# A change to a kernel

A Trainium2 kernel in raw Bass. Each change is traced through the code before it is run; then its result is given, and at the end why.

## The inputs

From the reference program:

~~~python
kernel_name = 'mk_metaformer_d2_conv_nchw256_r2_0f2673'
~~~

The reference program's inputs, by name, type and shape:

~~~text
x: float32 [2, 128, 48, 48]
L0_conv_qkv_w: float32 [384]
L0_conv_qkv_b: float32 [384]
L0_conv_out_w: float32 [128, 128]
L0_conv_pos_table: float32 [225, 8]
L0_ffn_router_w: float32 [8, 128]
L0_ffn_w1: float32 [8, 128, 128]
L0_ffn_b1: float32 [8, 128]
L0_ffn_w2: float32 [8, 128, 128]
L0_ffn_b2: float32 [8, 128]
L1_conv_W1: float32 [1, 1, 9, 1, 1]
L1_conv_W2: float32 [32, 1, 9, 9]
L1_conv_conv1_w: float32 [32, 128]
L1_conv_conv1_b: float32 [32]
L1_conv_conv2_w: float32 [128, 32]
L1_conv_conv2_b: float32 [128]
L1_conv_gn1_g: float32 [32]
L1_conv_gn1_b: float32 [32]
L1_conv_gnm_g: float32 [32]
L1_conv_gnm_b: float32 [32]
L1_conv_gn2_g: float32 [128]
L1_conv_gn2_b: float32 [128]
L1_ffn_gate_w: float32 [128, 16]
L1_ffn_gate_b: float32 [16]
L1_ffn_w1: float32 [16, 128, 256]
L1_ffn_w2: float32 [16, 128, 256]
L1_ffn_w3: float32 [16, 256, 128]
~~~

## The kernel

This version passes the check below. Parts that the changes do not touch are left out, as marked.

~~~python
import concourse.bass as bass
from concourse import mybir
from contextlib import ExitStack
def metaformer_program(nc, x_tok, params, consts, pos_bias, out_wT, conv1_wT, conv2_wT, w2_rows, w1_conv,
                       router_wT, gate_wT, gate_b, moe0_w1, moe0_w2, moe0_b1, moe0_b2, moe1_w12, moe1_w3, out):
    fp32 = mybir.dt.float32
    i32 = mybir.dt.int32
    ALU = mybir.AluOpType
    ACT = mybir.ActivationFunctionType
    AX = mybir.AxisListType.X
    ds = bass.ds
    P = 128
    NB = 2
    IMG = 48
    NT = IMG * IMG
    TT = NT // P
    HEADS, HD, WS, WK = 8, 16, 4, 8
    NW = IMG // WS
    HW_ = NW // 2
    STEPS = 2 * NW
    Q = WS * WS
    KEYS = WK * WK
    GRID = NW + 1
    GROW = GRID * Q
    TG = 3
    NG = TT // TG
    EX = (8, 16)
    RING = 4
    GW = 1
    BITS = 4
    J = -(-((2 * NT + (P - 1) * EX[1]) // P) // RING) * RING
    WORDS = J // RING
    EMAX = max(EX)
# ... lines 34 to 40 left out
    KX, KA = 9, 3
    names = {}
    ctx = ExitStack()
    with ctx:
        def sb(name, shape, dt=fp32):
            return ctx.enter_context(nc.sbuf_tensor(name, shape, dt))
        def S(name):
            if name not in names:
                names[name] = ctx.enter_context(nc.semaphore(name))
            return names[name]
# ... lines 51 to 54 left out
        comb_dram = [nc.dram_tensor(f"combine{b}", (NG * ROWS, P), fp32).ap() for b in range(NB)]
        XT = [sb(f"residual{b}", [P, TT, P]) for b in range(NB)]
        TN = [sb(f"normed{b}", [P, TT, P]) for b in range(NB)]
        QY = [sb(f"qy{b}", [P, NT]) for b in range(NB)]
        big = sb("padded_or_w12", [P, EX[1] * 512 + 4 * RING * P])
        KG = [big[:, b * GRID * GROW:(b + 1) * GRID * GROW].rearrange("p (y n) -> p y n", n=GROW) for b in range(NB)]
# ... lines 61 to 76 left out
        gath = sb("gathered_or_att", [P, 2 * TT * P])
        G = [gath[:, k * TT * P:(k + 1) * TT * P].rearrange("p (t c) -> p t c", c=P) for k in range(2)]
# ... lines 79 to 84 left out
        OS = [att2[:, (2 + h) * W:(3 + h) * W].rearrange("p (a h w q) -> p a h w q", a=2, h=2, q=Q) for h in range(2)]
        TOEP = sb("toeplitz", [P, KA * KX, P])
        CON = sb("consts", [P, 5 * P + HEADS // 2 + 2 + 32 + 7 * 32 + EMAX + J + TT + RING])
        IDN, TRI, ONE, G2, G8 = (CON[:, k * P:(k + 1) * P] for k in range(5))
        o = 5 * P
        HM, PAR, I32, DJ = CON[:, o:o + 4], CON[:, o + 4:o + 6], CON[:, o + 6:o + 38], CON[:, o + 38:o + 38 + 224]
        o += 38 + 224
        REV, JI, T128 = CON[:, o:o + EMAX], CON[:, o + EMAX:o + EMAX + J], CON[:, o + EMAX + J:o + EMAX + J + TT]
        o += EMAX + J + TT
        POW = CON[:, o:o + RING]
        PRM = sb("params", [P, 16])
        (QW, QB, KW, KB, VW, VB, C1B, N1G, N1B, NMG, NMB, C2B, N2G, N2B) = (PRM[:, k:k + 1] for k in range(14))
# ... lines 97 to 102 left out
        W2R = sb("conv_rows", [P, 12, KX])
        W1C = sb("conv_chan", [P, 9])
        BAND = sb("band", [P, 32])
        BND = sb("band_term", [P, 32])
# ... lines 107 to 111 left out
        STT = [sb(f"ln_stats{b}", [P, TT, 6]) for b in range(NB)]
        LNV = [sb(f"ln_values{k}", [P, 7, TT]) for k in range(2)]
        RT = sb("route", [P, 6, EMAX * TT])
        RS = sb("route_small", [P, 8, EMAX])
        RV = sb("route_rows", [P, 4, TT])
# ... lines 117 to 119 left out
        COMB = sb("combine", [P, NG, EX[0], TG])
        POS = [sb(f"slot{b}", [P, 2, TT], i32) for b in range(NB)]
        GATE = [sb(f"gate{b}", [P, 2, TT]) for b in range(NB)]
        o = 0
        def carve(n, width):
            nonlocal o
            views = [att2[:, o + k * width:o + (k + 1) * width] for k in range(n)]
            o += n * width
# ... lines 128 to 132 left out
        CMT = [a.rearrange("p (g n) -> p g n", n=P) for a in carve(NB, NG * P)]
# ... lines 134 to 136 left out
        XG, YG = ([big[:, o + (2 * k + h) * RING * P:o + (2 * k + h + 1) * RING * P].rearrange("p (r c) -> p r c", c=P)
                   for h in range(2)] for k in range(2))
        XS, YS = ([g[h][:, r, :] for h in range(2) for r in range(RING)] for g in (XG, YG))
# ... lines 140 to 142 left out
        def of_step(a, wy, hf):
            return a[:, :].rearrange("p (r w h q) -> p r w h q", w=HW_, h=2, q=Q)[:, wy, :, hf, :]
        def attend(step, n):
            def at(k):
                b, s = divmod(n - k, STEPS)
                return (n - k, b, s // 2) if 0 <= b < NB else None
            step(n % 2, at)
        block = ctx.enter_context(nc.Block())
        def groups(kind, *where):
            return [(kind, *where, g) for g in range(NG)]
        def every(start, step, pieces):
            return [(start + int(k * step), piece) for k, piece in enumerate(pieces)]
        def taps(b, first, last):
            return [("XT", b, m, min(m + 3, last)) for m in range(first, last, 3)]
        def normed(*ln):
            return [("LN", *ln), ("SQ", *ln), ("LV", *ln), *groups("LT", *ln)]
        def choice(l, b, first, last):
            return [("RC", l, b, k) for k in range(first, last)]
        def routing(l, b):
            return [*normed("LR", l, b), *groups("RT", l, b), ("LG", l, b), ("RC", l, b, 0), ("RE", l, b)]
        def beside(kind, first, last, pieces):
            marks = {}
            for n, piece in pieces:
                marks.setdefault(n, []).append(piece)
            assert all(first <= n < last for n in marks)
            for n in range(first, last):
# ... lines 169 to 186 stand in the diff
            (33, ("RX", 1)), *every(28, 4, groups("AN", "LR", 0, 1))])
        order += [("LN", "XL", 0)]
        order += beside("D", half + DLAG, DN + DLAG, [
            (52, ("SQ", "XL", 0)), (52, ("LV", "XL", 0)), *every(53, 1, groups("LT", "XL", 0)), *every(54, 1, groups("XG", 0)),
            *every(56, 2, groups("AN", "XL", 0)), (61, ("XC", 0)), (62, ("XCE", 0)), (62, ("GN", "XC", 0)), (65, ("GS", "XC", 0)), (67, ("GQ", "XC", 0)),
            (69, ("XCH", 0)), *every(71, 1, taps(0, 0, 54)), (89, ("GN", "XM", 0)), (91, ("GS", "XM", 0)), (93, ("GQ", "XM", 0)), (95, ("XMH", 0)),
            *every(96, 1, [("XU", 0, n) for n in range(4)])])
        order += [*normed("XL", 1), *[("XU", 0, n) for n in range(4, 8)], ("GN", "XU", 0), *groups("XG", 1), ("GS", "XU", 0), ("GQ", "XU", 0),
                  ("XC", 1), ("XCE", 1), ("GN", "XC", 1), ("GS", "XC", 1), ("GQ", "XC", 1), ("XCH", 1), *groups("XUH", 0),
                  *taps(1, 0, 9), *groups("XZ", 0), *groups("AN", "XL", 1), *taps(1, 9, 24), *routing(1, 0), *taps(1, 24, 54),
                  *choice(1, 0, 1, 6), ("GN", "XM", 1), ("GS", "XM", 1), ("RP", 0), ("GQ", "XM", 1), ("XMH", 1), ("RS", 0),
                  *[("XU", 1, n) for n in range(8)], ("GN", "XU", 1), ("GS", "XU", 1), ("GQ", "XU", 1), *groups("XUH", 1), *groups("XZ", 1),
                  *routing(1, 1), *choice(1, 1, 1, 6), ("RP", 1), ("RS", 1),
                  *[("M", b) for b in range(NB)], *[("F", b) for b in range(NB)]]
        group_no = {ph: k for k, ph in enumerate(ph for ph in order if ph[0] in ("LNA", "YA", "RT", "LG", "RX", "XG", "XZ"))}
        lns = [ph[1:] for ph in order if ph[0] == "LN"]
        gns = [ph[1:] for ph in order if ph[0] == "GN"]
        normed_by = {"LNA": ("LNA",), "XG": ("XL",), "RT": ("LR",)}
# ... lines 205 to 213 stand in the diff
            return ln[0] in ("LNA", "LR", "XL") and not (g % 2 == 0 and tuple(ln) in (("LNA", 0), ("LNA", 1), ("XL", 1), ("LR", 1, 0), ("LR", 1, 1)))
        lt_of = {k: [ph[1:] for ph in order if ph[0] == "LT" and on_act(*ph[1:]) == k] for k in (False, True)}
        def ln_set(ln):
            return LNV[lns.index(ln) % 2]
        def ln_wait(eng, *ph):
            k = on_act(*ph)
            eng.wait_ge(S("ln_done_act" if k else "ln_done_dve"), lt_of[k].index(ph) + 1)
        def ln_wait_all(eng, *ln):
            for k in (False, True):
                mine = [g for g in range(NG) if on_act(*ln, g) == k]
                if mine:
                    ln_wait(eng, *ln, mine[-1])
        def t_bank(n):
            return banks[t_banks[n]]
        def t_wait_full(eng, n):
            eng.wait_ge(S("t_full"), n + 1)
        def t_wait_read(eng, n):
            eng.wait_ge(S(f"t_read{t_banks[n]}"), t_turn[n] + 1)
        def t_wait_bank(eng, n):
            if t_turn[n]:
                eng.wait_ge(S(f"t_read{t_banks[n]}"), t_turn[n])
            if n >= behind_attention:
                eng.wait_ge(S("attn_y"), NB * NW)
        def t_wait_all_read(eng, *ph):
            last = [group_no[(*ph, g)] for g in range(NG)]
            for k in sorted({t_banks[n] for n in last}):
                t_wait_read(eng, max(n for n in last if t_banks[n] == k))
        def t_read(ins, n):
            ins.then_inc(S(f"t_read{t_banks[n]}"), 1)
        def normed_group(pe, *ph):
            kind, *where, b, g = ph
            ln_wait(pe, *normed_by[kind], *where, b, g)
            pe_group(pe, group_no[ph], [TN[b][:, g * TG + k, :] for k in range(TG)])
        def pe_group(pe, n, srcs):
            t_wait_bank(pe, n)
            for k, a in enumerate(srcs):
                ins = nc.tensor.transpose(t_bank(n)[:, k * P:(k + 1) * P], a, IDN)
# ... lines 251 to 255 left out
        def gn_cols(ph):
            name, b = ph
            return banks[{"XC": C1, "XM": TAP, "XU": UP}[name][b][0]][:, DG:DG + 2]
# ... lines 259 to 263 left out
        def gather_part(t):
            return t // TG if t < TT - 1 else NG
        def run(**phases):
            for name, *where in order:
                if name in phases:
                    phases[name](*where)
        def tile_groups(eng, b, step, lag, experts=True):
            E = EX[1]
# ... lines 272 to 289 left out
            n = J // RING
            turns = (n - 2) // 2
            group(0, 0, 0, first=True)
            group(1, 1, 1)
            with eng.Fori(1, turns + 1) as turn:
                for h in range(2):
                    group(turn * 2 + h, h, turn * 2 + h)
            for q in range(2 * turns + 2, n):
                group(q, q % 2, q)
            group(n, n % 2, None, last=True)
# ... lines 300 to 306 stand in the diff
                    sp.dma_start(BIAS[:, :], pos_bias).then_inc(S("consts_in"), 16)
                    sp.dma_start(OWT[:, :], out_wT).then_inc(S("consts_in"), 16)
            for dst, src in ((C1W, conv1_wT), (C2W, conv2_wT), (W1C, w1_conv), (RW[0], router_wT), (RW[1], gate_wT), (GB, gate_b)):
                sp.dma_start(dst[:, :], src).then_inc(S("small_in"), 16)
            sp.dma_start(W2R[:, :, :], w2_rows).then_inc(S("small_in"), 16)
            sp.dma_start(W1E[:, :, :], moe0_w1).then_inc(S("moe0_in"), 16)
            sp.dma_start(W2E[:, :, :], moe0_w2).then_inc(S("moe0_in"), 16)
            sp.dma_start(B1C[:, :], moe0_b1).then_inc(S("moe0_in"), 16)
            sp.dma_start(B2D[:, :], moe0_b2).then_inc(S("moe0_in"), 16)
            sp.dma_start(W3[:, :, :, :], moe1_w3).then_inc(S("moe1_in"), 16)
            def grid(b):
                return xv_dram[b].rearrange("(y x n) c -> y x n c", y=GRID, x=GRID)
            def windows_out(b):
                ln_wait_all(sp, "LNA", b)
                two = grid(b)[0:NW].rearrange("(g two) x n c -> two g x n c", two=2)
                tn = TN[b][:, :, :].rearrange("p (g k) c -> p k g c", k=TG)
                for k, half, x0, p0, p1 in ((0, 0, 0, 0, P), (1, 0, 8, 0, P // 2), (1, 1, 0, P // 2, P), (2, 1, 4, 0, P)):
                    dst = two[half][:, x0:x0 + (p1 - p0) // Q].rearrange("g x n c -> (x n) g c")
                    sp.dma_start(dst, tn[p0:p1, k]).then_inc(S(f"window_rows{b}"), 16)
            def window_right(b):
                v = grid(b)
                sp.wait_ge(S(f"window_rows{b}"), 64)
                right = v[0:NW].rearrange("y x (a e) c -> x y a e c", e=WS)
                for e in range(WS):
                    sp.dma_start(right[NW][:, :, e], right[NW - 1][:, :, WS - 1]).then_inc(S(f"window_right{b}"), 16)
            def window_bottom(b):
                sp.wait_ge(S(f"window_right{b}"), 16 * WS)
                rows = xv_dram[b].rearrange("(y x a f) c -> y x a (f c)", y=GRID, x=GRID, a=WS)
                sp.dma_start(rows[NW], rows[NW - 1][:, WS - 1:WS].broadcast_to([GRID, WS, WS * P])).then_inc(S(f"window_bottom{b}"), 16)
            def values(n):
                b, s = divmod(n, STEPS)
# ... lines 338 to 340 left out
                if s == STEPS - 2:
# ... lines 342 to 344 left out
                for yb in range(2):
                    src = grid(b)[row + yb][hf:hf + NW].rearrange("(n w x) q c -> w (x q) n c", w=2, x=2)
                    for wl in range(2):
                        p0 = KEYS * wl + 2 * Q * yb
                        sp.dma_start(VT[n % 4][p0:p0 + 2 * Q], src[wl]).then_inc(S(f"v_in{n % 4}"), 16)
# ... lines 350 to 353 left out
            def combine_rows(b):
                t_wait_read(sp, group_no[("RX", b)])
                sp.dma_start(comb_dram[b][0:P, :], CMS[:, 0:P]).then_inc(S(f"comb_stored{b}"), 16)
                sp.dma_start(comb_dram[b][P:NG * ROWS, :], CMS[0:NG * ROWS - P, P:2 * P]).then_inc(S(f"comb_stored{b}"), 16)
                sp.wait_ge(S(f"comb_stored{b}"), 32)
                sp.dma_start(CMT[b][0:ROWS, :, :], comb_dram[b].rearrange("(g r) p -> r g p", r=ROWS)).then_inc(S(f"comb_rows{b}"), 16)
            def gates(k):
                b, q = divmod(k, 2 * NG)
                if k >= 3:
                    sp.wait_ge(S("gated"), 4 * (k - 2))
                rows = comb_dram[b][q * 4 * TG:(q + 1) * 4 * TG, :].rearrange("r p -> (r p)")
                sp.dma_start(GB_[k % 3].rearrange("p e n -> p (e n)"), rows.unsqueeze(0).broadcast_to([P, 4 * DG])).then_inc(S(f"gates{k % 3}"), 16)
            def moe(b):
                n = J // RING
                ys = ys_dram[b].rearrange("(q r p) c -> q p r c", p=P, r=RING)
                def load(q, h, b=b):
# ... lines 370 to 372 left out
                    elif b:
# ... lines 374 to 378 left out
                def load_first(b):
                    sp.wait_ge(S(f"scattered{b}"), 16 * 2 * TT)
# ... lines 381 to 389 left out
                for q in range(2 * turns, n):
                    if q + 2 < n:
                        load(q + 2, q % 2)
                    elif q == n - 1 and b == 0:
# ... lines 394 to 397 left out
            for n in range(NB * STEPS):
# ... lines 399 to 408 left out
            sp.wait_ge(S("probs"), NB * STEPS)
            gates(0)
            sp.wait_ge(S("p_transposed"), NB * STEPS)
            gates(1)
            sp.wait_ge(S("weighed"), NB * STEPS)
            gates(2)
            sp.wait_ge(S("attn_y"), NB * NW)
            sp.wait_ge(S("scores"), NB * STEPS)
            for k in range(3, 4 * NG):
# ... lines 418 to 421 left out
                if k == 2 * NG - 1:
# ... lines 423 to 426 left out
            moe(0)
            moe(1)
            for b in range(NB):
                for g in range(NG):
                    sp.wait_ge(S("out_ready"), b * NG + g + 1)
                    sp.dma_start(out[b, :, g * TG:(g + 1) * TG, :], XT[b][:, g * TG:(g + 1) * TG, :]).then_inc(S("out_stored"), 16)
            sp.wait_ge(S("out_stored"), 16 * NB * NG)
        @block.gpsimd
        def _(pool):
# ... lines 436 to 459 stand in the diff
                out_ = QBD[n % 4].rearrange("p w (h q) -> p w h q", q=Q)
                nc.gpsimd.tensor_tensor(out_, of_step(QY[b], row, n % 2).unsqueeze(2).broadcast_to([P, HW_, HEADS // 2, Q]),
                                        HM.unsqueeze(1).unsqueeze(3).broadcast_to([P, HW_, HEADS // 2, Q]),
                                        ALU.mult).then_inc(S("qbd"), 1)
            def shift(n):
                hf = n % 2
                pool.wait_ge(S("maxed"), n + 1)
                sb_ = SB_[hf].rearrange("p (w k) -> p w k", k=KEYS)
                nc.gpsimd.tensor_tensor(sb_, sb_, MXS[:, hf, :].unsqueeze(2).broadcast_to([P, HW_, KEYS]), ALU.subtract).then_inc(S("shifted"), 1)
            def norm(n):
# ... lines 470 to 475 left out
                nc.gpsimd.tensor_tensor(pn, pe_, RRC[:, hf, :].unsqueeze(2).broadcast_to([P, HW_, KEYS]), ALU.mult).then_inc(S("probs"), 1)
            def att(hf, at):
# ... lines 478 to 486 left out
            def add_normed(*ph):
                *ln, g = ph
                b, tiles = ln[-1], slice(g * TG, (g + 1) * TG)
                ln_wait(pool, *ph)
                nc.gpsimd.tensor_tensor(XT[b][:, tiles, :], XT[b][:, tiles, :], TN[b][:, tiles, :], ALU.add).then_inc(S(f"normed_added{b}"), 1)
            def dense(n):
                if n < DN:
# ... lines 494 to 497 left out
                    nc.gpsimd.tensor_tensor(HB[n % DRING], HB[n % DRING], GB_[k % 3][:, n % 4, :], ALU.mult).then_inc(S("gated"), 1)
            def pad(b):
# ... lines 500 to 502 left out
            def scatter(b):
                pool.wait_ge(S(f"routed{b}"), 1)
                pool.wait_ge(S(f"sorted_zero{b}"), 16 * (J // RING))
                for t in range(TT):
                    for k in range(2):
                        nc.gpsimd.indirect_dma_start(xs_dram[b], bass.IndirectOffsetOnAxis(ap=POS[b][:, k, t:t + 1], axis=0),
                                                     TN[b][:, t, :], None).then_inc(S(f"scattered{b}"), 16)
            def gather(b):
                for h in range(2):
                    pool.wait_ge(S(f"ys_out{h}"), 16 * (b + 1) * through_buffer(h))
                if b == 0:
                    pool.wait_ge(S("gated"), DN)
                for t in range(TT):
                    if b and t % TG == 0:
                        pool.wait_ge(S("out_ready"), t // TG + 1)
                    for k in range(2):
# ... lines 519 to 530 stand in the diff
                if n >= 2:
                    pe.wait_ge(S("biased"), n - 1)
                for w in range(HW_):
                    k0 = (2 * w + hf) * Q
                    for m in (slice(0, P // 2), slice(P // 2, P)):
                        ins = nc.tensor.matmul(banks[2 + hf][m, w * KEYS:(w + 1) * KEYS], QBD[n % 4][m, w, :],
                                               KG[b][m, row:row + 2, k0:k0 + 2 * Q], start=True, stop=True)
                ins.then_inc(S("scores"), 1)
            def transposes(n):
                hf = n % 2
# ... lines 541 to 558 left out
            def project(n, b, row):
                r = row + b * NW
# ... lines 561 to 563 left out
                for a in range(2):
                    ins = nc.tensor.matmul(banks[1][:, 0:NW * Q], OWP[:, a, :], OS[row % 2][:, a].rearrange("p h w q -> p (h w q)"),
                                           start=(a == 0), stop=(a == 1))
                ins.then_inc(S("projected"), 1)
            def att(hf, at):
# ... lines 569 to 578 left out
            def attended(b, g):
                pe.wait_ge(S("attn_y"), b * NW + 2 * g + 2)
                pe_group(pe, group_no[("YA", b, g)], [QY[b][:, (g * TG + k) * P:(g * TG + k + 1) * P] for k in range(TG)])
            def logits(l, b):
                E, n = EX[l], group_no[("LG", l, b)]
                if l == 0 and b == 0:
                    pe.wait_ge(S("small_in"), 16 * 7)
                t_wait_all_read(pe, "RT", l, b)
                t_wait_bank(pe, n)
                for t in range(TT):
                    ins = nc.tensor.matmul(t_bank(n)[:, t * E:(t + 1) * E], CM[b][:, t * P:(t + 1) * P], RW[l][:, :], start=True, stop=True)
                ins.then_inc(S("t_full"), 1)
            def comb_rows(b):
# ... lines 592 to 595 left out
                nc.tensor.transpose(t_bank(n)[:, 0:P], c[:, 0:P], IDN)
                nc.tensor.transpose(t_bank(n)[0:NG * ROWS - P, P:2 * P], c[:, P:NG * ROWS], IDN).then_inc(S("t_full"), 1)
            def dense(n):
                def hid(n):
                    b, m = divmod(n, NG * EX[0])
                    g, e = divmod(m, EX[0])
                    if n == 0:
                        pe.wait_ge(S("moe0_in"), 64)
                        pe.wait_ge(S("biased"), NB * STEPS)
                    if e == 0:
                        t_wait_read(pe, group_no[("RT", 0, b, g)])
# ... lines 607 to 610 left out
                def ym(n):
                    gg, e = divmod(n, EX[0])
                    b, g = divmod(gg, NG)
                    acc = banks[YBANK[gg % 2]]
                    pe.wait_ge(S("gated"), n + 1)
                    if e == 0:
                        if g == 0:
                            pe.wait_ge(S(f"comb_rows{b}"), 16)
                            pe.wait_ge(S("pt_out"), NB * STEPS)
# ... lines 620 to 622 left out
                    for t in range(TG):
                        ins = nc.tensor.matmul(acc[:, t * P:(t + 1) * P], HB[n % DRING][:, t * P:(t + 1) * P], W2E[:, e, :],
                                               start=False, stop=(e == EX[0] - 1 and t == TG - 1))
# ... lines 626 to 630 left out
            def route_b(b):
                E = EX[1]
                pe.wait_ge(S("chosen"), b + 1)
                nc.tensor.matmul(banks[6][:, 0:TT * E], TRI, RT[:, 5, 0:TT * E], start=True, stop=True)
                nc.tensor.matmul(banks[7][:, 0:TT * E], ONE, RT[:, 5, 0:TT * E], start=True, stop=True).then_inc(S("prefix"), 1)
            def moe(b):
                if b == 0:
                    pe.wait_ge(S("moe1_in"), 16 * (1 + EX[1] // 2))
                    for k in range(NB):
                        t_wait_all_read(pe, "RT", 1, k)
# ... lines 641 to 676 left out
            def group_stats(name, b):
                n, mat = gns.index((name, b)), G8 if name == "XU" else G2
# ... lines 679 to 682 left out
            def conv1(b):
                t_wait_all_read(pe, "XG", b)
                if b == 0:
                    pe.wait_ge(S("o_out"), NB * STEPS)
# ... lines 687 to 689 left out
                for hh in range(2):
                    for r in range(4):
                        ins = nc.tensor.matmul(banks[C1[b][hh]][32 * r:32 * r + 32, 0:HALF], C1W[:, :],
                                               xin[:, hh * NW * NW // 2:(hh + 1) * NW * NW // 2, r, :], start=True, stop=True)
                ins.then_inc(S("conv1"), 1)
            def taps(b, first, last):
                if first == 0:
                    pe.wait_ge(S("hp_ready"), b + 1)
                    if b == 0:
                        pe.wait_ge(S("toeplitz"), 4)
                    else:
                        pe.wait_ge(S("y_read"), NB * NG)
                for m in range(first, last):
                    hh, n = divmod(m, KA * KX)
                    a, kx = divmod(n, KX)
                    ins = nc.tensor.matmul(banks[TAP[b][hh]][:, 0:HALF], TOEP[:, n, :],
                                           HP[b][:, hh * NW // 2 + a:hh * NW // 2 + a + NW // 2, kx:kx + IMG],
                                           start=(n == 0), stop=(n == KA * KX - 1))
                if last == 2 * KA * KX:
# ... lines 709 to 720 left out
            def conv_sum(b, g):
                pe.wait_ge(S("z3_ready"), b * NG + g + 1)
                pe_group(pe, group_no[("XZ", b, g)], [QY[b][:, (g * TG + k) * P:(g * TG + k + 1) * P] for k in range(TG)])
            run(LNA=lambda *w: normed_group(pe, "LNA", *w), A=lambda n: attend(att, n), YA=attended, RT=lambda *w: normed_group(pe, "RT", *w), LG=logits, RX=comb_rows,
                D=dense, RP=route_b, M=moe, XG=lambda *w: normed_group(pe, "XG", *w), XC=conv1, XT=taps, GS=group_stats, XU=conv2, XZ=conv_sum)
        @block.scalar
        def _(act):
            def sqrt_of(*ph):
                act.wait_ge(S("ln_var"), lns.index(ph) + 1)
                lv = ln_set(ph)
                nc.scalar.activation(lv[:, 4, :], lv[:, 3, :], ACT.Sqrt).then_inc(S("ln_std"), 1)
            def normalize(*ph):
# ... lines 733 to 736 left out
                lv = ln_set(ln)
                act.wait_ge(S("ln_coef"), lns.index(ln) + 1)
                if ln == ("LR", 0, b):
                    act.wait_ge(S(f"window_rows{b}"), 64)
                for t in range(g * TG, (g + 1) * TG):
                    ins = nc.scalar.activation(TN[b][:, t, :], XT[b][:, t, :], ACT.Identity, bias=lv[:, 6, t:t + 1], scale=lv[:, 5, t:t + 1])
                ins.then_inc(S("ln_done_act"), 1)
            def evac(dst, *ph):
                n, g = group_no[ph], ph[-1]
# ... lines 746 to 757 stand in the diff
                hf = n % 2
                act.wait_ge(S("shifted"), n + 1)
                if n >= 2:
                    act.wait_ge(S("probs"), n - 1)
                nc.scalar.activation(PE_[hf], SB_[hf], ACT.Exp).then_inc(S("exps"), 1)
            def outs(n):
                hf = n % 2
                act.wait_ge(S("p_transposed"), n + 1)
                if n == 0:
# ... lines 767 to 773 left out
            def o_out(n, b, row):
                hf, r = n % 2, row + b * NW
# ... lines 776 to 778 left out
                nc.scalar.activation(OS[row % 2][:, :, hf].rearrange("p a w q -> p w a q"), banks[6 + hf][:, 0:192].rearrange("p (w a q) -> p w a q", a=2, q=Q),
                                     ACT.Identity, bias=VB, scale=VW).then_inc(S("o_out"), 1)
            def y_out(b, row):
                act.wait_ge(S("projected"), row + 1 + b * NW)
                nc.scalar.activation(QY[b][:, :].rearrange("p (r w h q) -> p r w h q", w=HW_, h=2, q=Q)[:, row].rearrange("p w h q -> p h w q"),
                                     banks[1][:, 0:NW * Q].rearrange("p (h w q) -> p h w q", h=2, q=Q), ACT.Copy).then_inc(S("attn_y"), 1)
            def att(hf, at):
# ... lines 786 to 793 left out
            def logit_exp(l, b):
# ... lines 795 to 798 left out
                nc.scalar.activation(RT[:, 1, 0:TT * EX[l]], RT[:, 0, 0:TT * EX[l]], ACT.Exp).then_inc(S("logit_exp"), 1)
            def dense(n):
# ... lines 801 to 806 left out
            def moe(b):
# ... lines 808 to 817 left out
                def tail(j, r, h):
                    act.wait_ge(S("y_full1"), j + 1 + b * J)
                    ys_free(act, b, j, r, h)
                    nc.scalar.activation(YS[h * RING + r], banks[6 + r % 2][:, 0:P], ACT.Copy).then_inc(S("y_ready"), 1)
# ... lines 822 to 830 left out
            def gn_sqrt(name, b):
                gv, n = GVB[b], gns.index((name, b))
                act.wait_ge(S("gn_var"), n + 1)
                nc.scalar.activation(gv[:, 6:7], gv[:, 5:6], ACT.Sqrt).then_inc(S("gn_std"), 1)
            def gn_coef(name, b):
                act.wait_ge(S("gn_coef"), gns.index((name, b)) + 1)
# ... lines 837 to 843 left out
            def conv_padded(b):
                norm = gn_coef("XC", b)
                act.wait_ge(S("pad_zero"), b + 1)
                for hh in range(2):
                    ins = nc.scalar.activation(HP[b][:, 1 + hh * NW // 2:1 + (hh + 1) * NW // 2, 4:4 + IMG],
# ... lines 849 to 855 left out
            def conv2(b, n):
                cm = CM[b][:, :].rearrange("p (n y x) -> p n y x", y=WS, x=WS)
                r, hh = divmod(n, 2)
                act.wait_ge(S("up"), b * 8 + n + 1)
                nc.scalar.activation(cm[:, hh * NW * NW // 2:(hh + 1) * NW * NW // 2, r, :],
                                     banks[UP[b][n % len(UP[b])]][:, 0:HALF].rearrange("p (n x) -> p n x", x=WS),
                                     ACT.Identity, bias=C2B).then_inc(S("up_out"), 1)
            def conv_out(b, g):
                norm = gn_coef("XU", b)
                cols = slice(g * DG, (g + 1) * DG)
                nc.scalar.activation(QY[b][:, cols], CM[b][:, cols], ACT.Relu, **norm).then_inc(S("z3_ready"), 1)
            def route_a(l, b, g):
# ... lines 868 to 875 stand in the diff
            chain = [0]
            def link(ins):
                chain[0] += 1
                ins.then_inc(S("dve_chain"), 1)
                dve.wait_ge(S("dve_chain"), chain[0])
            tt, ts = nc.vector.tensor_tensor, nc.vector.tensor_scalar
            def tile_stats(b, g):
                for t in range(g * TG, (g + 1) * TG):
                    ins = nc.vector.bn_stats(STT[b][:, t, :], XT[b][:, t, :])
                if g == NG - 1:
                    link(ins)
            def layer_norm(*ph):
                b, eps = ph[-1], 1e-5 if ph[0] == "LR" else 1e-6
                n, lv = lns.index(ph), ln_set(ph)
# ... lines 890 to 892 left out
                tt(lv[:, 0, :], me, mo, ALU.add)
                tt(lv[:, 1, :], me, mo, ALU.subtract)
                link(tt(lv[:, 2, :], ve, vo, ALU.add))
                ts(lv[:, 0, :], lv[:, 0, :], 0.5, None, ALU.mult)
                link(tt(lv[:, 1, :], lv[:, 1, :], lv[:, 1, :], ALU.mult))
                link(nc.vector.scalar_tensor_tensor(lv[:, 3, :], lv[:, 1, :], float(P // 4), lv[:, 2, :], ALU.mult, ALU.add))
                ts(lv[:, 3, :], lv[:, 3, :], 1.0 / P, eps, ALU.mult, ALU.add).then_inc(S("ln_var"), 1)
            def coefficients(*ph):
                lv = ln_set(ph)
                dve.wait_ge(S("ln_std"), lns.index(ph) + 1)
                link(nc.vector.reciprocal(lv[:, 5, :], lv[:, 4, :]))
                nc.vector.scalar_tensor_tensor(lv[:, 6, :], lv[:, 0, :], -1.0, lv[:, 5, :], ALU.mult, ALU.mult).then_inc(S("ln_coef"), 1)
            def normalize(*ph):
                *ln, g = ph
                b, lv = ln[-1], ln_set(tuple(ln))
                if on_act(*ph):
                    return
                for t in range(g * TG, (g + 1) * TG):
                    ins = ts(TN[b][:, t, :], XT[b][:, t, :], lv[:, 0, t:t + 1], lv[:, 5, t:t + 1], ALU.subtract, ALU.mult)
                ins.then_inc(S("ln_done_dve"), 1)
            def prepare():
                dve.wait_ge(S("consts_in"), 64)
                ts(QS[:, 0:1], QW, HD ** -0.5, None, ALU.mult)
                ts(QS[:, 1:2], QB, HD ** -0.5, None, ALU.mult).then_inc(S("q_scaled"), 1)
                for a in range(2):
# ... lines 918 to 934 stand in the diff
                nc.vector.tensor_copy(rows[:, NW], rows[:, NW - 1, WS - 1:WS].broadcast_to([P, WS, GRID, WS])).then_inc(S("edge"), 1)
            def three(ap):
                return ap.rearrange("p (w k) -> p w k", k=KEYS)
            def top(n):
                hf = n % 2
                dve.wait_ge(S("scores"), n + 1)
                if n >= 2:
                    dve.wait_ge(S("exps"), n - 1)
                tt(three(SB_[hf]), three(banks[2 + hf][:, 0:W]), BIAS[:, :].unsqueeze(1).broadcast_to([P, HW_, KEYS]), ALU.add).then_inc(S("biased"), 1)
                dve.wait_ge(S("biased"), n + 1)
                nc.vector.tensor_reduce(MXS[:, hf, :], three(SB_[hf]), AX, ALU.max).then_inc(S("maxed"), 1)
            def sums(n):
                hf = n % 2
                dve.wait_ge(S("exps"), n + 1)
                nc.vector.tensor_reduce(RSM[:, hf, :], three(PE_[hf]), AX, ALU.add).then_inc(S("summed"), 1)
# ... lines 950 to 953 left out
            def att(hf, at):
# ... lines 955 to 958 left out
            def add_group(m, b, g):
                t_wait_full(dve, m)
                xt = XT[b][:, g * TG:(g + 1) * TG, :]
                t_read(tt(xt, xt, t_bank(m)[:, 0:TG * P].rearrange("p (t c) -> p t c", c=P), ALU.add), m)
            def attended(b, g):
                add_group(group_no[("YA", b, g)], b, g)
            def attended_stats(b, g):
                t_wait_read(dve, group_no[("YA", b, g)])
                tile_stats(b, g)
            def route_views(l):
                E = EX[l]
                return (lambda k: RT[:, k, 0:TT * E].rearrange("p (t e) -> p t e", e=E), [RV[:, k, :] for k in range(4)],
                        lambda v: v.unsqueeze(2).broadcast_to([P, TT, E]), lambda v: v.unsqueeze(1).broadcast_to([P, TT, E]))
            def choose(l, b, piece):
                E, n = EX[l], l * NB + b
                c = TT * E
                row, v, over_e, over_t = route_views(l)
                if piece == 0:
                    m = group_no[("LG", l, b)]
                    t_wait_full(dve, m)
                    lg = t_bank(m)[:, 0:c].rearrange("p (t e) -> p t e", e=E)
                    if l == 0:
                        link(nc.vector.tensor_reduce(v[0], lg, AX, ALU.max))
                        t_read(tt(row(0), lg, over_e(v[0]), ALU.subtract), m)
                    else:
                        t_read(tt(row(0), lg, over_t(GB[:, :]), ALU.add), m)
# ... lines 985 to 987 left out
                if piece == 1:
                    dve.wait_ge(S("logit_exp"), n + 1)
                    link(nc.vector.tensor_reduce(v[0], row(1), AX, ALU.add))
                    link(nc.vector.reciprocal(v[1], v[0]))
                    link(tt(row(1), row(1), over_e(v[1]), ALU.mult))
                if piece in (2, 3):
# ... lines 994 to 996 left out
                    link(tt(row(0), row(0), over_t(REV[:, 0:E]), ALU.mult))
                    link(nc.vector.tensor_reduce(v[2], row(0), AX, ALU.max))
                    link(tt(row(2 + k), row(0), over_e(v[2]), ALU.is_equal))
                    if k == 0:
                        link(nc.vector.scalar_tensor_tensor(row(1), row(2), -2.0, row(1), ALU.mult, ALU.add))
                if piece == 4:
                    if l:
                        tt(row(5), row(2), row(3), ALU.add).then_inc(S("chosen"), 1)
                    link(tt(v[2], v[0], v[1], ALU.add))
# ... lines 1006 to 1008 left out
                    tt(GATE[b][:, 0, :], v[0], v[3], ALU.mult)
                    ins = tt(GATE[b][:, 1, :], v[1], v[3], ALU.mult)
                    if l == 0:
                        link(ins)
                if piece == 5 and l == 0:
                    tt(row(0), row(2), over_e(GATE[b][:, 0, :]), ALU.mult)
                    link(tt(row(1), row(3), over_e(GATE[b][:, 1, :]), ALU.mult))
                    parts = [RT[:, k, 0:c].rearrange("p (g t e) -> p g t e", e=E, t=TG) for k in range(2)]
                    tt(COMB[:, :, :, :].rearrange("p g e t -> p g t e"), parts[0], parts[1], ALU.add).then_inc(S("comb_set"), 1)
            def comb_rows(b):
                m = group_no[("RX", b)]
                t_wait_full(dve, m)
                if b:
                    dve.wait_ge(S("comb_stored0"), 32)
                n = NG * ROWS - P
                link(nc.vector.tensor_copy(CMS[:, 0:P], t_bank(m)[:, 0:P]))
                t_read(nc.vector.tensor_copy(CMS[0:n, P:2 * P], t_bank(m)[0:n, P:2 * P]), m)
            def dense(n):
                if n >= DLAG and (n - DLAG) % EX[0] == EX[0] - 1:
                    added((n - DLAG) // EX[0])
            def added(gg):
                b, g = divmod(gg, NG)
                dve.wait_ge(S(f"normed_added{b}"), g + 1)
                dve.wait_ge(S("y_used"), EX[0] * (gg + 1))
                xt = XT[b][:, g * TG:(g + 1) * TG, :]
                tt(xt, xt, banks[YBANK[gg % 2]][:, 0:DG].rearrange("p (t c) -> p t c", c=P), ALU.add).then_inc(S("y_read"), 1)
# ... lines 1035 to 1037 left out
                if g == NG - 1:
                    dve.wait_ge(S("y_read"), gg + 1)
                    tile_stats(b, g)
            def slots(b):
                l, E = 1, EX[1]
                c = TT * E
                row, v, over_e, over_t = route_views(l)
                dve.wait_ge(S("prefix"), b + 1)
                tot = RT[:, 0, 0:c].rearrange("p (e t) -> p e t", t=TT)
                one = RT[:, 1, 0:c].rearrange("p (e t) -> p e t", t=TT)
                nc.vector.memset(RT[:, 1, 0:c], 1.0).then_inc(S("dve_chain"), 1)
# ... lines 1049 to 1051 left out
                link(nc.vector.tensor_tensor_scan(RT[:, 4, 0:c], RT[:, 1, 0:c], RT[:, 0, 0:c], 0.0, ALU.mult, ALU.add))
                run_ = RT[:, 4, 0:c].rearrange("p (e t) -> p e t", t=TT)
                cnt, nt, st, en = (RS[:, k, 0:E] for k in range(4))
                nc.vector.tensor_copy(cnt, run_[:, :, TT - 1])
                link(tt(tot, run_, tot, ALU.subtract))
                tmp = RT[:, 1, 0:c].rearrange("p (e t) -> p e t", t=TT)
                link(tt(tmp, cnt.unsqueeze(2).broadcast_to([P, E, TT]), T128.unsqueeze(1).broadcast_to([P, E, TT]), ALU.is_gt))
                link(nc.vector.tensor_reduce(nt, tmp, AX, ALU.add))
# ... lines 1060 to 1081 left out
            def moe(b):
# ... lines 1083 to 1087 left out
                def first(j, r):
# ... lines 1089 to 1091 left out
                    tt(HID[r][:, :], SG[r % 2][:, :], banks[2 + r % 2][:, 256:512], ALU.mult).then_inc(S("hid1"), 1)
# ... lines 1093 to 1104 left out
            def combine(b):
                for g in range(NG):
                    for part in range(g, g + (2 if g == NG - 1 else 1)):
                        tiles = [t for t in range(g * TG, (g + 1) * TG) if gather_part(t) == part]
                        dve.wait_ge(S(f"gathered{part}"), 16 * 2 * len(tiles) * (b + 1))
                        for k in range(2):
                            for t in tiles:
                                ins = nc.vector.scalar_tensor_tensor(XT[b][:, t, :], G[k][:, t, :], GATE[b][:, k, t:t + 1], XT[b][:, t, :], ALU.mult, ALU.add)
# ... lines 1113 to 1115 left out
            def gn(ph, chunks, gamma, beta):
# ... lines 1117 to 1123 left out
                tt(gv[:, 1:2], gv[:, 4:5], gv[:, 3:4], ALU.add).then_inc(S("gn_in"), 1)
# ... lines 1125 to 1129 left out
                ts(gv[:, 5:6], gv[:, 5:6], 1e-5, None, ALU.add).then_inc(S("gn_var"), 1)
# ... lines 1131 to 1146 left out
            def conv_sum(b, g):
                if g == 0:
                    dve.wait_ge(S(f"normed_added{b}"), 2 * NG)
# ... lines 1150 to 1156 left out
def constants():
    import numpy as np
    P, E, J, TT = 128, 16, 52, 18
# ... lines 1160 to 1169 left out
def kernel(**inputs):
# ... lines 1171 to 1175 left out
    P = 128
# ... lines 1177 to 1183 left out
    index = ((qi - 4 * ky - ty + 7) * 15 + (qj - 4 * kx - tx + 7)).reshape(16, 64)
# ... lines 1185 to 1207 left out
    for name in arrays:
        arrays[name] = np.ascontiguousarray(arrays[name])
        args.append(nc.dram_tensor("in_" + name, arrays[name].shape, _mybir.dt.from_np(arrays[name].dtype), kind="ExternalInput").ap())
    args.append(nc.dram_tensor("out", (2, P, 18, P), _mybir.dt.float32, kind="ExternalOutput").ap())
# ... lines 1212 to 1215 left out
~~~

## The check

Each version is built for the chip and then run in the instruction-level simulator with its race detector on. The run must end, and the outputs must be finite and agree with the reference within bounds. A version can fail by a data race, a semaphore race, a deadlock, NaN or inf, wrong values, a read of memory that it has not written, or a refusal by the build. The simulator fills memory that was never written with NaN and refuses most reads of bytes that still belong to an earlier tile. The race detector takes semaphore waits and drains, with what follows from them, as order. Queue order serves between TensorE's matmuls and transposes, except in the row-tile case below; on another engine it does not order a compute instruction's write after an earlier compute instruction's read, whatever the distance. It also counts as data races, when nothing orders them, two engines on one PSUM bank and 32-partition quadrant, reads included; two matmuls from different row tiles of one tiling mode into one bank and quadrant; and two Pool instructions in which different Q7 cores both read or both write the same 16 partitions, the cores being counted from each operand's start partition. A wait on an engine's compute instruction covers its earlier compute instructions. Most reads of SBUF or PSUM bytes last written under another tensor's name are refused, padding included.

## Change 1, to the kernel above

~~~diff
--- before.py
+++ after.py
@@ -169,18 +169,17 @@
                 yield (kind, n)
                 yield from marks.get(n, ())
         half, shared = DN // 2, NB * STEPS
-        order = [("PRE",), *groups("ST", 0), ("LN", "LNA", 0), ("SQ", "LNA", 0), *groups("ST", 1)[:3], ("LV", "LNA", 0), *groups("LT", "LNA", 0),
-                 *groups("ST", 1)[3:], ("LN", "LNA", 1)]
-        for g in range(NG):
-            order += [("LNA", 0, g), ("KE", 0, g)]
-        order += [("SQ", "LNA", 1), ("EDGE", 0), ("LV", "LNA", 1), *groups("LT", "LNA", 1)]
+        KEYS_FIRST, QUERIES_FIRST = [0, 2, 4], [1, 3, 5]
+        order = [*groups("ST", 0), ("LN", "LNA", 0), ("PRE",), ("SQ", "LNA", 0), *groups("ST", 1)[:2], ("LV", "LNA", 0), *groups("LT", "LNA", 0)]
+        order += [*groups("LNA", 0), *[("KE", 0, g) for g in KEYS_FIRST + QUERIES_FIRST], *[("QE", 0, g) for g in QUERIES_FIRST + KEYS_FIRST]]
+        order += [("EDGE", 0), *groups("ST", 1)[2:], ("LN", "LNA", 1), ("SQ", "LNA", 1), ("LV", "LNA", 1), *groups("LT", "LNA", 1)]
         order += beside("A", 0, shared + 8, [
             *every(3, 3, groups("LNA", 1)), *every(3, 3, groups("KE", 1)), (20, ("EDGE", 1)),
             *every(12, 4, groups("YA", 0)), *every(13, 4, groups("YS", 0)),
             (34, ("LN", "LR", 0, 0)), (34, ("SQ", "LR", 0, 0)), (35, ("LV", "LR", 0, 0)), *every(36, 1, groups("LT", "LR", 0, 0)),
             *every(37, 1.5, groups("RT", 0, 0)), (46, ("LG", 0, 0)), (47, ("RC", 0, 0, 0)), (47, ("RE", 0, 0)), *every(48, 1, choice(0, 0, 1, 6)),
             (53, ("RX", 0)), *every(36, 4, groups("YA", 1)[:5]), *every(37, 4, groups("YS", 1)[:5])])
-        order += [("YA", 1, NG - 1), ("YS", 1, NG - 1), ("LN", "LR", 0, 1)]
+        order += [("TO",), ("YA", 1, NG - 1), ("YS", 1, NG - 1), ("LN", "LR", 0, 1)]
         order += beside("D", 0, half + DLAG, [
             (3, ("SQ", "LR", 0, 1)), (3, ("LV", "LR", 0, 1)), *every(5, 2, groups("LT", "LR", 0, 1)), *every(7, 2, groups("RT", 0, 1)),
             *every(2, 4, groups("AN", "LR", 0, 0)), (19, ("LG", 0, 1)), (20, ("RC", 0, 1, 0)), (21, ("RE", 0, 1)), *every(22, 1, choice(0, 1, 1, 6)),
@@ -205,9 +204,9 @@
         first_a, last_a = order.index(("A", 0)), order.index(("A", shared + 7))
         in_attention = [first_a < order.index(ph) < last_a for ph in group_no]
         t_banks = []
-        for inside in in_attention:
-            t_banks.append(0 if inside or not t_banks else 1 - t_banks[-1])
-        t_turn = [t_banks[:n].count(k) for n, k in enumerate(t_banks)]
+        for n, inside in enumerate(in_attention):
+            t_banks.append(n if n < NG else 0 if inside else 1 - t_banks[-1])
+        t_turn = [t_banks[NG:n].count(k) for n, k in enumerate(t_banks)]
         behind_attention = max(n for n, inside in enumerate(in_attention) if inside) + 1
         def on_act(*ph):
             *ln, g = ph
@@ -300,7 +299,9 @@
         @block.sync
         def _(sp):
             for b in range(NB):
-                sp.dma_start(XT[b][:, :, :], x_tok[b]).then_inc(S(f"x_in{b}"), 16)
+                width = TG if b == 0 else TT
+                for t in range(0, TT, width):
+                    sp.dma_start(XT[b][:, t:t + width, :], x_tok[b][:, t:t + width, :]).then_inc(S(f"x_in{b}{t // width}"), 16)
                 if b == 0:
                     sp.dma_start(CON[:, :], consts).then_inc(S("consts_in"), 16)
                     sp.dma_start(PRM[:, :], params).then_inc(S("consts_in"), 16)
@@ -436,24 +437,26 @@
             nc.gpsimd.memset(ZER[:, :], 0.0).then_inc(S("zeros_set"), 1)
             nc.gpsimd.memset(HP[0][:, :, :], 0.0).then_inc(S("pad_zero"), 1)
             nc.gpsimd.memset(PTB, 0.0).then_inc(S("pt_zero"), 1)
-            pool.wait_ge(S("consts_in"), 64)
-            pool.wait_ge(S("small_in"), 16 * 7)
-            for a in range(KA):
+            def toeplitz():
+                pool.wait_ge(S("consts_in"), 64)
+                pool.wait_ge(S("small_in"), 16 * 7)
+                for a in range(KA):
+                    for r in range(4):
+                        nc.gpsimd.tensor_tensor(TOEP[:, a * KX:(a + 1) * KX, 32 * r:32 * r + 32], I32.unsqueeze(1).broadcast_to([P, KX, 32]),
+                                                W2R[:, 4 * a - r + 3, :].unsqueeze(2).broadcast_to([P, KX, 32]), ALU.mult)
+                nc.gpsimd.tensor_scalar(BAND[:, :], DJ[:, 0:32], W1C[:, 1:2], None, ALU.mult).then_inc(S("band"), 1)
+                for j in range(1, 7):
+                    nc.gpsimd.tensor_scalar(BND[:, :], DJ[:, 32 * j:32 * j + 32], W1C[:, j + 1:j + 2], None, ALU.mult).then_inc(S("band"), 1)
+                    pool.wait_ge(S("band"), 2 * j)
+                    nc.gpsimd.tensor_tensor(BAND[:, :], BAND[:, :], BND[:, :], ALU.add).then_inc(S("band"), 1)
+                    pool.wait_ge(S("band"), 2 * j + 1)
                 for r in range(4):
-                    nc.gpsimd.tensor_tensor(TOEP[:, a * KX:(a + 1) * KX, 32 * r:32 * r + 32], I32.unsqueeze(1).broadcast_to([P, KX, 32]),
-                                            W2R[:, 4 * a - r + 3, :].unsqueeze(2).broadcast_to([P, KX, 32]), ALU.mult)
-            nc.gpsimd.tensor_scalar(BAND[:, :], DJ[:, 0:32], W1C[:, 1:2], None, ALU.mult).then_inc(S("band"), 1)
-            for j in range(1, 7):
-                nc.gpsimd.tensor_scalar(BND[:, :], DJ[:, 32 * j:32 * j + 32], W1C[:, j + 1:j + 2], None, ALU.mult).then_inc(S("band"), 1)
-                pool.wait_ge(S("band"), 2 * j)
-                nc.gpsimd.tensor_tensor(BAND[:, :], BAND[:, :], BND[:, :], ALU.add).then_inc(S("band"), 1)
-                pool.wait_ge(S("band"), 2 * j + 1)
-            for r in range(4):
-                blk = TOEP[32 * r:32 * r + 32, KX + KX // 2, 32 * r:32 * r + 32]
-                nc.gpsimd.tensor_tensor(blk, blk, BAND[32 * r:32 * r + 32, :], ALU.add).then_inc(S("toeplitz"), 1)
-                pool.wait_ge(S("toeplitz"), r + 1)
+                    blk = TOEP[32 * r:32 * r + 32, KX + KX // 2, 32 * r:32 * r + 32]
+                    nc.gpsimd.tensor_tensor(blk, blk, BAND[32 * r:32 * r + 32, :], ALU.add).then_inc(S("toeplitz"), 1)
+                    pool.wait_ge(S("toeplitz"), r + 1)
             def queries(n, b, row):
                 if n % STEPS == 0:
+                    pool.wait_ge(S("consts_in"), 64)
                     pool.wait_ge(S("q_ready"), NG * (b + 1))
                 if n >= 4:
                     pool.wait_ge(S("scores"), n - 3)
@@ -519,12 +522,12 @@
                         nc.gpsimd.indirect_dma_start(G[k][:, t, :], None, ys_dram[b],
                                                      bass.IndirectOffsetOnAxis(ap=POS[b][:, k, t:t + 1], axis=0)
                                                      ).then_inc(S(f"gathered{gather_part(t)}"), 16)
-            run(A=lambda n: attend(att, n), AN=add_normed, D=dense, XC=pad, RS=scatter, F=gather)
+            run(A=lambda n: attend(att, n), TO=toeplitz, AN=add_normed, D=dense, XC=pad, RS=scatter, F=gather)
         @block.tensor
         def _(pe):
             def scores(n, b, row):
                 hf = n % 2
-                if n % STEPS == 0:
+                if n == STEPS:
                     t_wait_all_read(pe, "LNA", b)
                 pe.wait_ge(S("edge"), b + 1)
                 pe.wait_ge(S("qbd"), n + 1)
@@ -746,12 +749,13 @@
                 t_wait_full(act, n)
                 t_read(nc.scalar.activation(dst[:, g * TG * P:(g + 1) * TG * P], t_bank(n)[:, 0:TG * P], ACT.Copy), n)
             def lna(b, g):
-                if b == 1:
-                    return
-                if g == 0:
+                if g == QUERIES_FIRST[0]:
+                    act.wait_ge(S("consts_in"), 64)
                     act.wait_ge(S("q_scaled"), 1)
                 n = group_no[("LNA", b, g)]
                 t_wait_full(act, n)
+                if g in KEYS_FIRST:
+                    act.wait_ge(S("keys0"), KEYS_FIRST.index(g) + 1)
                 src = t_bank(n)[:, 0:TG * P]
                 nc.scalar.activation(QY[b][:, g * TG * P:(g + 1) * TG * P], src, ACT.Identity, bias=QS[:, 1:2], scale=QS[:, 0:1]).then_inc(S("q_ready"), 1)
             def expo(n):
@@ -868,8 +872,8 @@
                 if l == 1:
                     act.wait_ge(S("z3_ready"), (b + 1) * NG)
                 evac(CM[b], "RT", l, b, g)
-            act.wait_ge(S("consts_in"), 64)
-            run(SQ=sqrt_of, LT=normalize, LNA=lna, A=lambda n: attend(att, n), RT=route_a, RE=logit_exp, D=dense, M=moe,
+            nc.scalar.preload_act_table(ACT.Sqrt)
+            run(SQ=sqrt_of, LT=normalize, QE=lna, A=lambda n: attend(att, n), RT=route_a, RE=logit_exp, D=dense, M=moe,
                 XG=lambda b, g: evac(QY[b], "XG", b, g), XCE=conv1, GQ=gn_sqrt, XCH=conv_padded, XMH=conv_mid, XU=conv2, XUH=conv_out)
         @block.vector
         def _(dve):
@@ -918,17 +922,26 @@
                     ins = ts(OWP[:, a, :], OWT[:, :], PAR[:, a:a + 1], None, ALU.mult)
                 link(ins)
             def first_stats(b, g):
-                dve.wait_ge(S(f"x_in{b}"), 16)
+                dve.wait_ge(S(f"x_in{b}{0 if b else g}"), 16)
                 tile_stats(b, g)
             def keys(b, g):
                 n = group_no[("LNA", b, g)]
+                t_wait_full(dve, n)
                 if b == 1:
-                    t_wait_full(dve, n)
                     ts(QY[b][:, g * TG * P:(g + 1) * TG * P], t_bank(n)[:, 0:TG * P], QS[:, 0:1], QS[:, 1:2], ALU.mult, ALU.add).then_inc(S("q_ready"), 1)
-                dve.wait_ge(S("q_ready"), b * NG + g + 1)
-                t_read(ts(KG[b][:, 2 * g:2 * g + 2, 0:NW * Q], t_bank(n)[:, 0:TG * P].rearrange("p (v n) -> p v n", v=2), KW, KB, ALU.mult, ALU.add), n)
+                    dve.wait_ge(S("q_ready"), b * NG + g + 1)
+                elif g in QUERIES_FIRST:
+                    dve.wait_ge(S("q_ready"), QUERIES_FIRST.index(g) + 1)
+                ins = ts(KG[b][:, 2 * g:2 * g + 2, 0:NW * Q], t_bank(n)[:, 0:TG * P].rearrange("p (v n) -> p v n", v=2), KW, KB, ALU.mult, ALU.add)
+                if b == 0:
+                    ins.then_inc(S("keys0"), 1)
+                else:
+                    t_read(ins, n)
             def edges(k):
-                t_wait_all_read(dve, "LNA", k)
+                if k == 0:
+                    dve.wait_ge(S("keys0"), NG)
+                else:
+                    t_wait_all_read(dve, "LNA", k)
                 right = KG[k].rearrange("p y (x a e) -> p x y a e", a=WS, e=WS)
                 link(nc.vector.tensor_copy(right[:, NW, 0:NW], right[:, NW - 1, 0:NW, :, WS - 1:WS].broadcast_to([P, NW, WS, WS])))
                 rows = KG[k].rearrange("p y (x a e) -> p y a x e", a=WS, e=WS)
~~~

### Trace

1. Hunks in order.
- Order: LNA 0 is prepared first. PRE moves behind LN. KE 0 runs 0,2,4,1,3,5, the new QE 0 runs 1,3,5,0,2,4, and a new `("TO",)` follows attention.
- Bank plan: groups 0..5 take banks 0..5, and `t_turn` counts only from group NG.
- SP: x_tok[0] is loaded in six parts on x_in00..x_in05, and x_tok[1] on x_in10.
- Pool: the TOEP build becomes `toeplitz`, and a consts_in wait enters `queries`.
- PE: the LNA read wait stays for n == STEPS only.
- ACT: `lna` loses its b == 1 exit and gains consts_in and keys0 waits. The top-level consts_in wait gives way to `preload_act_table`.
- DVE: per-part x_in waits, `keys` with keys0, and `edges(0)` on keys0.

2. Bank numbering. The first six phases of `group_no` are LNA 0 0..5, since QE and KE are not in its list. So t_banks[0..5] = 0..5. Group 6 is (LNA,1,0), placed at A step 3, which is inside, so bank 0. The later in-attention groups are also 0. The first outside group, (YA,1,5), gets 1 - 0 = 1, and banks alternate from there. For n ≤ 6 the slice `t_banks[NG:n]` is empty, so t_turn is 0. For n = 7 it is 1, for n = 8 it is 2. The only t_read names used are t_read0 and t_read1. Since b = 0 keys no longer call `t_read`, group 6 is the first increment of t_read0, and its waiters ask for 0 + 1 = 1. The counts agree.

3. Does group 6 overwrite bank 0 while it is still being read, given that `t_wait_bank` does nothing at t_turn 0? Readers of bank 0 are DVE (KE 0 0) and ACT (QE 0 0). PE reaches group 6 after A 0, whose `scores` waits `edge` ≥ 1 and `qbd` ≥ 1. The edge increment comes after `dve.wait_ge(S("keys0"), NG)`, so all six key reads are finished. The qbd increment comes after Pool's `q_ready` ≥ 6, so all six ACT reads are finished. Both waits precede group 6 on PE's queue. The body of PE's `att` is left out, but step 0 has only `scores` valid with its operands. The same two waits protect banks 2 and 3 against the scores matmuls, and banks 1, 4 and 5 against later stages. This also carries the dropped LNA wait at n = 0.

4. Can ACT and DVE read one bank together? The PSUM page forbids this, reads included. DVE keys for 0, 2, 4 need only t_full 1, 3, 5, and give keys0 = 1, 2, 3. ACT queries for 1, 3, 5 need t_full 2, 4, 6, and give q_ready = 1, 2, 3. Then DVE on group 1 waits q_ready ≥ 1, on 3 waits ≥ 2, on 5 waits ≥ 3. ACT on group 0 waits keys0 ≥ 1, on 2 waits ≥ 2, on 4 waits ≥ 3. Each bank's second reader therefore follows its first. No cycle exists: the first three on each side need none of the other side's reads, and PE in groups 0..5 waits only for ln_done. PE writing bank g+1 while bank g is read uses different banks.

5. ln_done for LNA 0: `on_act` gives the even groups to DVE and the odd ones to ACT. DVE performs LN, PRE, ST 1 0..1, LV, LT before any KE. ACT performs SQ and LT before QE. DVE's LV waits ln_std, which ACT issues without needing consts. That closes without a loop. LN LNA 1 comes after EDGE 0 on DVE, and ACT reaches SQ LNA 1 after its QE list, whose waits on DVE are all met by earlier DVE work.

6. q_ready has two incrementing engines: ACT for 1..6, DVE for 7..12. Could a DVE increment satisfy a wait meant for ACT? The first DVE one follows t_full for group 6, which follows PE's qbd wait, which follows Pool's q_ready ≥ 6. Ordered. keys0 has only DVE.

7. Constants. PE reads IDN with no consts_in wait of its own. For group 0 it waits on ln_done_dve, incremented after `prepare`, whose first line is `dve.wait_ge(S("consts_in"), 64)`. Group 1 depends on ACT's normalize, itself behind ln_coef, which also follows PRE. ACT's first use of PRM or QS is QE 0 1, and g == 1 is QUERIES_FIRST[0], so consts_in and q_scaled are waited for there. Earlier ACT work reads lv and XT only. DVE's statistics use immediates such as 1e-6 and 1/P. `keys` reads KW and KB after PRE. Pool reads HM after its new wait at n = 0.

8. XT loads. t = 0,3,..,15 with width 3 gives names x_in00..x_in05. `first_stats(0, g)` waits x_in0g for the same three tiles. For b = 1 the loop runs once, and all stats wait x_in10. Each semaphore has one DMA and a full 16. ACT's reads of XT come behind ln_coef, hence behind every part. LNA 0 statistics close with the link at g = 5 before LN; ST 1 writes STT[1], ending in its own link before LN LNA 1.

9. LNV: `lns` still begins LNA 0, LNA 1, LR 0 0, so the sets are 0, 1, 0. LNA 1 writing set 1 meets no earlier reader.

10. Toeplitz. TO runs on Pool after the attention phases and ahead of dense work. PE's first read is behind `toeplitz` ≥ 4 in `taps(0, ...)`, in the second half of D. TOEP, BAND, BND, W2R and W1C each have their own tensor. small_in loads are issued early by SP and depend on nothing. Could the blocks starting at partition 32r clash between Q7 cores, for instance core 0 writing TOEP rows 32..47 that core 2 wrote? The wait on band = 13 covers all earlier Pool work, and each block is followed by a wait r + 1, so dense work begins behind toeplitz ≥ 4. The lost small_in wait on Pool mattered elsewhere only through logits, where PE has `pe.wait_ge(S("small_in"), 16 * 7)`.

11. The Pool memsets of ZER, HP[0] and PTB now run with no wait before `queries`, which writes QBD. No printed line shows these overlapping, and their consumers have zeros_set, pad_zero and pt_zero. The declarations of PTB and QBD are left out.

12. Edges. `right` reads KG written by DVE after keys0 ≥ 6; the copy is linked, then `rows` follows and increments edge. For k = 1 all six groups are on bank 0, and `t_wait_all_read` waits for the last.

13. `nc.scalar.preload_act_table(ACT.Sqrt)` is a new call. The Trainium skill does not say what the builder offers under that name; a table load itself is an ordinary ACT instruction that touches no tensor. Semaphores grow by six names, far from doubling a set that the printed code keeps moderate.

14. Weighing. The riskiest new access is PE's group 6 write into bank 0 with no t_read wait; `edge` with keys0, and `qbd` with q_ready, close it. The alternating bank reads are ordered in both directions without a cycle. The remaining doubt lies in left-out declarations and the preload call. The forecast is a pass.

Verdict before the run: it passes the check (chance of passing: 86 in 100).

### Result

The version passed the check. It also gave the right result on a Trainium2 chip.

## Why change 1 passed

A near version failed with a data race:

~~~text
PsumBankConflict: PSUM bank conflict (core 0): Activation READ(bank0) and the earlier DVE READ(bank0) both use PSUM bank 0, partitions 0-31, and nothing orders them: the earlier instruction is DVE instruction #47 and engine Activation is only synchronized with DVE instructions through #40.
[cut]
~~~

From that version to this one (the hunks that bear on the fault; 2 others are left out):

~~~diff
--- before.py
+++ after.py
@@ -170,7 +170,7 @@
                 yield from marks.get(n, ())
         half, shared = DN // 2, NB * STEPS
+        KEYS_FIRST, QUERIES_FIRST = [0, 2, 4], [1, 3, 5]
         order = [*groups("ST", 0), ("LN", "LNA", 0), ("PRE",), ("SQ", "LNA", 0), *groups("ST", 1)[:2], ("LV", "LNA", 0), *groups("LT", "LNA", 0)]
-        for g in range(NG):
-            order += [("LNA", 0, g), ("KE", 0, g)]
+        order += [*groups("LNA", 0), *[("KE", 0, g) for g in KEYS_FIRST + QUERIES_FIRST], *[("QE", 0, g) for g in QUERIES_FIRST + KEYS_FIRST]]
         order += [("EDGE", 0), *groups("ST", 1)[2:], ("LN", "LNA", 1), ("SQ", "LNA", 1), ("LV", "LNA", 1), *groups("LT", "LNA", 1)]
         order += beside("A", 0, shared + 8, [
@@ -750,11 +750,11 @@
                 t_read(nc.scalar.activation(dst[:, g * TG * P:(g + 1) * TG * P], t_bank(n)[:, 0:TG * P], ACT.Copy), n)
             def lna(b, g):
-                if b == 1:
-                    return
-                if g == 0:
+                if g == QUERIES_FIRST[0]:
                     act.wait_ge(S("consts_in"), 64)
                     act.wait_ge(S("q_scaled"), 1)
                 n = group_no[("LNA", b, g)]
                 t_wait_full(act, n)
+                if g in KEYS_FIRST:
+                    act.wait_ge(S("keys0"), KEYS_FIRST.index(g) + 1)
                 src = t_bank(n)[:, 0:TG * P]
                 nc.scalar.activation(QY[b][:, g * TG * P:(g + 1) * TG * P], src, ACT.Identity, bias=QS[:, 1:2], scale=QS[:, 0:1]).then_inc(S("q_ready"), 1)
@@ -874,5 +874,5 @@
                 evac(CM[b], "RT", l, b, g)
             nc.scalar.preload_act_table(ACT.Sqrt)
-            run(SQ=sqrt_of, LT=normalize, LNA=lna, A=lambda n: attend(att, n), RT=route_a, RE=logit_exp, D=dense, M=moe,
+            run(SQ=sqrt_of, LT=normalize, QE=lna, A=lambda n: attend(att, n), RT=route_a, RE=logit_exp, D=dense, M=moe,
                 XG=lambda b, g: evac(QY[b], "XG", b, g), XCE=conv1, GQ=gn_sqrt, XCH=conv_padded, XMH=conv_mid, XU=conv2, XUH=conv_out)
         @block.vector
@@ -931,7 +931,16 @@
                     ts(QY[b][:, g * TG * P:(g + 1) * TG * P], t_bank(n)[:, 0:TG * P], QS[:, 0:1], QS[:, 1:2], ALU.mult, ALU.add).then_inc(S("q_ready"), 1)
                     dve.wait_ge(S("q_ready"), b * NG + g + 1)
-                t_read(ts(KG[b][:, 2 * g:2 * g + 2, 0:NW * Q], t_bank(n)[:, 0:TG * P].rearrange("p (v n) -> p v n", v=2), KW, KB, ALU.mult, ALU.add), n)
+                elif g in QUERIES_FIRST:
+                    dve.wait_ge(S("q_ready"), QUERIES_FIRST.index(g) + 1)
+                ins = ts(KG[b][:, 2 * g:2 * g + 2, 0:NW * Q], t_bank(n)[:, 0:TG * P].rearrange("p (v n) -> p v n", v=2), KW, KB, ALU.mult, ALU.add)
+                if b == 0:
+                    ins.then_inc(S("keys0"), 1)
+                else:
+                    t_read(ins, n)
             def edges(k):
-                t_wait_all_read(dve, "LNA", k)
+                if k == 0:
+                    dve.wait_ge(S("keys0"), NG)
+                else:
+                    t_wait_all_read(dve, "LNA", k)
                 right = KG[k].rearrange("p y (x a e) -> p x y a e", a=WS, e=WS)
                 link(nc.vector.tensor_copy(right[:, NW, 0:NW], right[:, NW - 1, 0:NW, :, WS - 1:WS].broadcast_to([P, NW, WS, WS])))
~~~

The place most likely to break is the double read of each first-image bank: ACT `lna` for queries and DVE `keys` for keys both read `t_bank(n)`. The PSUM page and the check both count two engines reading one bank and quadrant as a conflict.

Here both directions are ordered. For groups 0, 2, 4 DVE reads first and ACT runs `act.wait_ge(S("keys0"), KEYS_FIRST.index(g) + 1)`. For 1, 3, 5 ACT reads first and DVE runs `dve.wait_ge(S("q_ready"), QUERIES_FIRST.index(g) + 1)`. Each side's first three reads need `t_full` and, on ACT, the constants and `q_scaled`, but none of the other side's reads, so no cycle forms.

The near version had neither wait. Its `q_ready` wait stood only under `b == 1`, and `lna` had only `t_wait_full` after the constants. The message names an ACT read of bank 0 against DVE instruction #47, with ACT synchronized only through #40; the pair is `lna(0, 0)` and `keys(0, 0)`. The printed DVE instructions count up to it: 18 statistics, 7 in `layer_norm`, 4 in `prepare`, 6 statistics, 2 coefficients and 9 in `normalize` make 46, so the first `keys` is #47. #40 is the last `normalize` of group 0, which ACT knows of through `ln_done_dve` and `t_full`. In the kernel before the change, `dve.wait_ge(S("q_ready"), b * NG + g + 1)` stood outside the `b == 1` branch and ordered DVE behind ACT.

The later write of bank 0 by group 6 is held by `edge`, behind `keys0` at 6, and by `qbd`, behind `q_ready` at 6. The near version on a chip: not run.

The trace in hindsight. Step 4 decided it: DVE order 0, 2, 4, 1, 3, 5 gives `keys0` 1 to 3 for ACT's later three, and ACT order 1, 3, 5, 0, 2, 4 gives `q_ready` 1 to 3 for DVE's later three. Step 3 rightly closed bank reuse, but leaned on the left-out body of PE's `att`.

Step 10 is false in "The lost small_in wait on Pool": `toeplitz` still has `pool.wait_ge(S("small_in"), 16 * 7)`; it is only later.

Step 11 left PTB and QBD open because their declarations are left out, and step 13 guessed about `preload_act_table` and the semaphore total. The pass settles that the build accepts the call and the added names, and that the detector saw no such overlap.

To carry over. When a change lets two engines read the same PSUM bank in a new order, check for each bank that semaphore waits or drains, with what follows from them, order the second reader behind the first reader's instruction, and that the two orders together form no cycle.
